# A change to a kernel

A Trainium2 kernel in Tile. Each change is traced through the code before it is run; then its result is given, and at the end why.

## The inputs

The reference program's inputs, by name, type and shape:

~~~text
x: float32 [32, 96, 56, 56]
L0_conv_w1: float32 [576, 96, 1, 1]
L0_conv_g1: float32 [576]
L0_conv_b1: float32 [576]
L0_conv_m1: float32 [576]
L0_conv_v1: float32 [576]
L0_conv_w2: float32 [576, 1, 3, 3]
L0_conv_g2: float32 [576]
L0_conv_b2: float32 [576]
L0_conv_m2: float32 [576]
L0_conv_v2: float32 [576]
L0_conv_se_w1: float32 [24, 576, 1, 1]
L0_conv_se_b1: float32 [24]
L0_conv_se_w2: float32 [576, 24, 1, 1]
L0_conv_se_b2: float32 [576]
L0_conv_w3: float32 [96, 576, 1, 1]
L0_conv_g3: float32 [96]
L0_conv_b3: float32 [96]
L0_conv_m3: float32 [96]
L0_conv_v3: float32 [96]
L1_conv_ln_g: float32 [2, 96]
L1_conv_ln_b: float32 [2, 96]
L1_conv_in_w: float32 [2, 96, 384]
L1_conv_conv_w: float32 [2, 192, 4]
L1_conv_conv_b: float32 [2, 192]
L1_conv_xproj_w: float32 [2, 192, 38]
L1_conv_dt_w: float32 [2, 6, 192]
L1_conv_dt_b: float32 [2, 192]
L1_conv_A_log: float32 [2, 192, 16]
L1_conv_Dp: float32 [2, 192]
L1_conv_out_w: float32 [2, 192, 96]
L1_conv_gp_w: float32 [96, 96]
L1_conv_gp_b: float32 [96]
L1_conv_fus_w: float32 [96, 192]
L1_conv_fus_b: float32 [96]
L1_conv_bn_g: float32 [96]
L1_conv_bn_b: float32 [96]
~~~

## The kernel

This version passes the check below. Parts that the changes do not touch are left out, as marked.

~~~python
from contextlib import ExitStack
import numpy as np
import concourse.bass as bass
import concourse.tile as tile
from concourse import bass_isa, mybir
from concourse._compat import with_exitstack
from concourse.masks import make_identity
F32 = mybir.dt.float32
AF = mybir.ActivationFunctionType
ALU = mybir.AluOpType
AX = mybir.AxisListType
PSUM = bass.MemoryType.PSUM
DRAM = bass.MemoryType.DRAM
EPS = 1e-5
B, C, H, W = 32, 96, 56, 56
L = H * W
HID, RED = 576, 24
NCT = 5
CTP = [128, 128, 128, 128, 64]
NL, NS, DIN, RANK, KC = 2, 16, 192, 6, 4
LC = 784
HB = LC // 2
NQ = L // LC
RB = HB // W
DG = 8
DB, SN = 32, 4
SG = NS // SN
NB = DIN // 64
NT = 2 * NB * SG
TK = 112
NK = LC // TK
# ... lines 32 to 38 left out
def conv_mamba_kernel(ctx, tc, a, out):
    nc = tc.nc
    v, s, g, pe, sp = nc.vector, nc.scalar, nc.gpsimd, nc.tensor, nc.sync
    const = ctx.enter_context(tc.tile_pool(name="const", bufs=1))
    dram = ctx.enter_context(tc.tile_pool(name="dram", bufs=1, space=DRAM))
    def halves(ap):
        return ap.rearrange("p (a l) -> p a l", a=2)
    x1d = [dram.tile([C, L], F32, name=f"x1d{b}", tag=f"x1d{b}") for b in range(B)]
    pred = [dram.tile([C, L], F32, name=f"pred{b}", tag=f"pred{b}") for b in range(B)]
    def load(name, shape):
        t = const.tile(list(shape), F32, name=name, tag=name)
        sp.dma_start(t, a[name])
        return t
    cp = load("cp", [C, NCP])
    epsc = const.tile([128, 1], F32, name="epsc", tag="epsc")
    v.memset(epsc, EPS)
    gpw = load("gpw", [C, C])
    fusw = load("fusw", [C, 2, C])
    g2 = const.tile([C, B], F32, name="g2", tag="g2")
    stats = const.tile([C, B * NQ * 2, 6], F32, name="stats", tag="stats")
    def bn_fold(pool, gam, bet, mean, var, p, n, name):
        inv = pool.tile([p, n], F32, name=f"inv{name}", tag=f"inv{name}")
        sh = pool.tile([p, n], F32, name=f"sh{name}", tag=f"sh{name}")
        s.activation(inv, var, AF.Sqrt, bias=epsc[:p])
# ... lines 63 to 67 left out
    with ExitStack() as ph:
        wts = ph.enter_context(tc.tile_pool(name="l0w", bufs=1))
        small = ph.enter_context(tc.tile_pool(name="l0s", bufs=2))
        xin = ph.enter_context(tc.tile_pool(name="l0x", bufs=3))
        hp3 = ph.enter_context(tc.tile_pool(name="l0hp", bufs=1))
        hid = ph.enter_context(tc.tile_pool(name="l0h", bufs=6))
        xo = ph.enter_context(tc.tile_pool(name="l0o", bufs=2))
        sps = ph.enter_context(tc.tile_pool(name="l0ps", bufs=2, space=PSUM))
        mm = ph.enter_context(tc.tile_pool(name="mm", bufs=3, space=PSUM))
        def banks(name):
            return mm.tile([128, 2, 512], F32, name=name, tag="mm")
        def loadw(name, shape):
            t = wts.tile(list(shape), F32, name=name, tag=name)
            sp.dma_start(t, a[name])
            return t
        hp = loadw("hp", [128, NCT, NHP])
        w1 = loadw("w1", [C, HID])
        w3 = loadw("w3", [128, NCT, C])
        sew1 = loadw("sew1", [128, NCT, RED])
        sew2 = loadw("sew2", [RED, NCT, 128])
        seb1 = loadw("seb1", [RED, 1])
        def fake_quant(w, p, shape, name):
            mx = small.tile([p, 1], F32, name=f"mx{name}", tag=f"mx{name}", bufs=1)
            sc = small.tile([p, 1], F32, name=f"sc{name}", tag=f"sc{name}", bufs=1)
            rs = small.tile([p, 1], F32, name=f"rs{name}", tag=f"rs{name}", bufs=1)
            q = small.tile([p, *shape], F32, name=f"q{name}", tag=f"q{name}", bufs=1)
            axis = AX.X if len(shape) == 1 else AX.XY
            v.tensor_reduce(mx, w, axis, ALU.max, apply_absolute_value=True)
            g.partition_all_reduce(sc, mx, p, bass_isa.ReduceOp.max)
            v.tensor_scalar(sc, sc, 1.0 / 127.0, None, ALU.mult)
            v.reciprocal(rs, sc)
            v.tensor_scalar(q, w, rs, None, ALU.mult)
            v.tensor_scalar(q, q, ROUND, ROUND, ALU.add, ALU.subtract)
            v.tensor_scalar(q, q, sc, None, ALU.mult)
# ... lines 102 to 106 left out
        inv1, sh1 = bn_fold(wts, hp[:, :, G1], hp[:, :, B1], hp[:, :, M1], hp[:, :, V1], 128, NCT, "1")
        inv2, sh2 = bn_fold(wts, hp[:, :, G2], hp[:, :, B2], hp[:, :, M2], hp[:, :, V2], 128, NCT, "2")
        inv3, sh3 = bn_fold(wts, cp[:, G3 : G3 + 1], cp[:, B3 : B3 + 1], cp[:, M3 : M3 + 1], cp[:, V3 : V3 + 1], C, 1, "3")
        ident = wts.tile([128, 128], F32, name="ident", tag="ident")
        make_identity(nc, ident)
        diag = {}
        for ct in sorted({ct for ct, _ in PE_HALVES}):
            d = wts.tile([128, 9, 128], F32, name=f"diag{ct}", tag=f"diag{ct}")
            for k in range(9):
                v.tensor_scalar(d[:, k, :], ident, hp[:, ct, TAP + k : TAP + k + 1], None, ALU.mult)
# ... lines 117 to 119 left out
        for i in range(NHB):
            t = hp3.tile([128, H + 2, W + 2], F32, name=f"hpad{i}", tag=f"hpad{i}")
            v.memset(t, 0.0)
            hpad.append(t)
        xs, h2s, pools = {}, {}, {}
        def load_x(b):
            xs[b] = xin.tile([C, L], F32, name=f"x{b}", tag="x")
            sp.dma_start(xs[b], a["x"][b])
        def expand(n):
            b, ct = divmod(n, NCT)
            p, hb = CTP[ct], hpad[n % NHB]
            for q in range(NQ):
                ps = banks(f"c1_{n}_{q}")
                for k in range(2):
                    c0 = q * LC + k * HB
                    pe.matmul(ps[:p, k, :HB], w1[:, ct * 128 : ct * 128 + p], xs[b][:, c0 : c0 + HB], start=True, stop=True)
                r0 = 1 + q * 2 * RB
                s.activation(
                    hb[:p, r0 : r0 + 2 * RB, 1 : W + 1].rearrange("p (a r) w -> p a r w", a=2),
                    ps[:p, :, :HB].rearrange("p a (r w) -> p a r w", w=W),
                    AF.Silu, bias=sh1[:p, ct : ct + 1], scale=inv1[:p, ct : ct + 1],
                )
        def depthwise(n):
            b, ct = divmod(n, NCT)
# ... lines 144 to 146 left out
            if ct == 0:
                pools[b] = small.tile([128, NCT, 4], F32, name=f"pool{b}", tag="pool", bufs=3)
            bias, scale = sh2[:p, ct : ct + 1], inv2[:p, ct : ct + 1]
            for half in range(2):
                c0 = half * (L // 2)
                if (ct, half) in PE_HALVES:
                    for q in range(NQ // 2):
                        ps = banks(f"dw_{n}_{half}_{q}")
                        for k in range(2):
                            r0 = half * (H // 2) + (2 * q + k) * RB
                            for t in range(9):
                                dy, dx = divmod(t, 3)
                                pe.matmul(
                                    ps[:p, k, :HB], diag[ct][:p, t, :p],
                                    hb[:p, r0 + dy : r0 + dy + RB, dx : dx + W],
                                    start=t == 0, stop=t == 8,
                                )
                        cq = c0 + q * LC
                        s.activation(halves(h2[:p, cq : cq + LC]), ps[:p, :, :HB], AF.Silu, bias=bias, scale=scale)
                else:
                    r0 = half * (H // 2)
                    acc = h2[:p, c0 : c0 + L // 2]
                    acc3 = acc.rearrange("p (r w) -> p r w", w=W)
                    for t in range(9):
                        dy, dx = divmod(t, 3)
                        src = hb[:p, r0 + dy : r0 + dy + H // 2, dx : dx + W]
                        tap = hp[:p, ct, TAP + t : TAP + t + 1]
                        if t == 0:
                            v.tensor_scalar(acc3, src, tap, None, ALU.mult)
                        else:
                            v.scalar_tensor_tensor(acc3, src, tap, acc3, ALU.mult, ALU.add)
                    s.activation(acc, acc, AF.Silu, bias=bias, scale=scale)
                v.tensor_reduce(pools[b][:p, ct, half : half + 1], h2[:p, c0 : c0 + L // 2], AX.X, ALU.add)
        def project(b):
            pool = pools.pop(b)
            hsum = small.tile([128, NCT], F32, name=f"hsum{b}", tag="hsum")
            for ct in range(NCT):
                p = CTP[ct]
                v.tensor_add(hsum[:p, ct : ct + 1], pool[:p, ct, 0:1], pool[:p, ct, 1:2])
            p1 = sps.tile([128, 512], F32, name=f"se1_{b}", tag="sps")
            for ct in range(NCT):
                p = CTP[ct]
                pe.matmul(p1[:RED, 0:1], sew1[:p, ct, :], hsum[:p, ct : ct + 1], start=ct == 0, stop=ct == NCT - 1)
            s1 = small.tile([RED, 1], F32, name=f"s1_{b}", tag="s1")
            s.activation(s1, p1[:RED, 0:1], AF.Silu, bias=seb1, scale=1.0 / L)
            p2 = sps.tile([128, 512], F32, name=f"se2_{b}", tag="sps")
            for ct in range(NCT):
                pe.matmul(p2[:, ct : ct + 1], sew2[:, ct, :], s1, start=True, stop=True)
            gate = small.tile([128, NCT], F32, name=f"gate{b}", tag="gate")
            v.tensor_add(gate, hp[:, :, SEB2], p2[:, :NCT])
            s.activation(gate, gate, AF.Sigmoid)
            w3s = small.tile([128, NCT, C], F32, name=f"w3s{b}", tag="w3s")
            for ct in range(NCT):
                v.tensor_scalar(w3s[:, ct, :], w3[:, ct, :], gate[:, ct : ct + 1], None, ALU.mult)
            xsum = small.tile([C, NQ], F32, name=f"xsum{b}", tag="xsum")
            for q in range(NQ):
                ps = banks(f"c3_{b}_{q}")
                for k in range(2):
                    c0 = q * LC + k * HB
                    for ct in range(NCT):
                        p = CTP[ct]
                        pe.matmul(
                            ps[:C, k, :HB], w3s[:p, ct, :], h2s[b * NCT + ct][:p, c0 : c0 + HB],
                            start=ct == 0, stop=ct == NCT - 1,
                        )
                x1 = xo.tile([C, LC], F32, name=f"x1_{b}_{q}", tag="x1")
                s.activation(halves(x1), ps[:C, :, :HB], AF.Identity, bias=sh3, scale=inv3)
                g.tensor_add(x1, x1, xs[b][:, q * LC : (q + 1) * LC])
                v.tensor_reduce(xsum[:, q : q + 1], x1, AX.X, ALU.add)
                sp.dma_start(x1d[b][:, q * LC : (q + 1) * LC], x1)
            xm = small.tile([C, 1], F32, name=f"xmean{b}", tag="xmean")
            v.tensor_reduce(xm, xsum, AX.X, ALU.add)
            p3 = sps.tile([128, 512], F32, name=f"gp1_{b}", tag="sps")
            pe.matmul(p3[:C, 0:1], gpw, xm, start=True, stop=True)
            gp = small.tile([C, 1], F32, name=f"gp{b}", tag="gp")
            s.activation(gp, p3[:C, 0:1], AF.Relu, bias=cp[:, GPB : GPB + 1], scale=1.0 / L)
            p4 = sps.tile([128, 512], F32, name=f"gp2_{b}", tag="sps")
            pe.matmul(p4[:C, 0:1], fusw[:, 1, :], gp, start=True, stop=True)
            s.activation(g2[:, b : b + 1], p4[:C, 0:1], AF.Identity, bias=cp[:, FUSB : FUSB + 1])
            xs.pop(b)
            for ct in range(NCT):
                h2s.pop(b * NCT + ct)
        load_x(0)
        load_x(1)
        expand(0)
        for n in range(B * NCT):
            if n + 1 < B * NCT:
                expand(n + 1)
            depthwise(n)
            b, ct = divmod(n, NCT)
            if ct == 0 and b > 0:
                project(b - 1)
            if ct == 0 and b > 0 and b + 1 < B:
                load_x(b + 1)
# ... lines 241 to 253 stand in the diff
            return pp.tile([128, 512], F32, name=name, tag="p")
        def wt(shape, tag, bufs, n):
# ... lines 256 to 266 stand in the diff
        v.tensor_reduce(rel, eye.rearrange("p (m s) -> p m s", s=SN), AX.X, ALU.add)
        def pieces():
            for m in range(DIN // DB):
                hc, c0 = divmod(m * DB, C)
                for h in range(2):
                    r0 = h * 64 + m % 2 * DB
                    yield slice(r0, r0 + DB), m // 2, h, slice(c0, c0 + DB), hc
        outw = wts.tile([128, NL, NB, C], F32, name="outw", tag="outwb")
        dp = wts.tile([128, NL, NB, 2], F32, name="dp", tag="dpb")
# ... lines 276 to 283 stand in the diff
        for j in range(SG):
            for m in range(DB // DG):
                pe.matmul(
                    ps[m * 32 : m * 32 + 32, j * NL * 2 * NB : (j + 1) * NL * 2 * NB], move[:, j].rearrange("p d s -> p (d s)"),
                    araw[:, :, m :: DB // DG], start=True, stop=True,
                )
        s.activation(acol, ps[:, : SG * NL * 2 * NB].rearrange("p (j i t) -> p j i t", j=SG, i=NL), AF.Exp)
# ... lines 291 to 299 stand in the diff
            pe.matmul(ps[: C + 1, : 2 * DIN], lnb[:, i, :], inw[:, i, :], start=True, stop=True)
            v.tensor_copy(inx[C : C + 1, i, :], ps[C : C + 1, :DIN])
            v.tensor_copy(wz[C : C + 1, i, :], ps[C : C + 1, DIN : 2 * DIN])
            gain = cp[:, LNG + i : LNG + i + 1]
            v.tensor_scalar(inx[:C, i, :], inw[:, i, :DIN], gain, None, ALU.mult)
            v.tensor_scalar(wz[:C, i, :], inw[:, i, DIN:], gain, None, ALU.mult)
            for h in range(2):
                cols = slice(h * C, h * C + C)
                ps, pb = bank(f"cw_{i}_{h}"), bank(f"cb_{i}_{h}")
                for o in range(KC + 1):
                    to = ps[: C + 1, o * C : o * C + C] if o < KC else pb[: C + 1, :C]
                    pe.matmul(to, dpc[:, i, h, o : o + 1].to_broadcast([C, C + 1]), eye[:C, :C], start=True, stop=True)
                v.tensor_mul(
                    wx[:, i, :, cols], ps[: C + 1, : KC * C].rearrange("p (o m) -> p o m", o=KC),
                    inx[:, i, cols].unsqueeze(1).to_broadcast([C + 1, KC, C]),
                )
                last_tap = wx[C : C + 1, i, KC - 1, cols]
                v.tensor_add(last_tap, last_tap, pb[C : C + 1, :C])
        wbc = wts.tile([128, NL, NB, 2, 2 * NS], F32, name="wbc", tag="wbc")
        g.memset(wbc, 0.0)
        wd = wts.tile([128, NL, NB, NB, 128], F32, name="wd", tag="wd")
        g.memset(wd, 0.0)
# ... lines 322 to 329 stand in the diff
                pe.matmul(ps[:RANK, i * C : i * C + C], xpw[:, i, h, :RANK], eye[:C, :C], start=True, stop=True)
            v.tensor_copy(xdt[:, :, h * C : h * C + C], ps[:RANK, : NL * C].rearrange("p (i m) -> p i m", i=NL))
            ps = bank(f"outt_{h}")
            pe.matmul(ps[:C, :C], oww[:, NL - 1, h, :], eye[:C, :C], start=True, stop=True)
            v.tensor_copy(outt[:, h * C : h * C + C], ps[:C, :C])
        for i in range(NL):
            for k in range(NB):
                ps = bank(f"wd_{i}_{k}")
                for h in range(2):
                    r = slice(h * 64, h * 64 + 64)
                    pe.matmul(ps[r, :DIN], xdt[:, i, k * 64 : k * 64 + 64], dtw[:, i, :], start=True, stop=True)
                    v.tensor_copy(wd[r, i, k, :, r], ps[r, :DIN].rearrange("p (k m) -> p k m", k=NB))
                v.tensor_scalar(dd[:, i, k, :], eye, dp[:, i, k, 1:2], None, ALU.mult)
        for k in range(NB):
            ps = bank(f"wf_{k}")
            for h in range(2):
                r = slice(h * 64, h * 64 + 64)
                pe.matmul(ps[r, :C], outt[:, k * 64 : k * 64 + 64], fusw[:, 0, :], start=True, stop=True)
            v.tensor_copy(outw[:, NL - 1, k, :], ps[:, :C])
        state = [wts.tile([128, NT], F32, name=f"state{i}", tag=f"state{i}") for i in range(NL)]
        xns = [[wts.tile([C + 1, KC - 1 + LC], F32, name=f"xn{i}{m}", tag=f"xn{i}{m}") for m in range(2)] for i in range(NL)]
# ... lines 351 to 494 stand in the diff
        def fetch(at):
            n, t = divmod(at, NT)
            if n >= len(units):
                return
            k, j, p = place(t)
            d = data[n]
            if j == 0:
                for tag in ("delta", "u"):
                    to = d[tag, k, p] = wt([128, LC], f"{tag}b", 4, f"{n}_{t}")
                    c0 = DB * (2 * k + p)
                    sp.dma_start(to, d[tag][c0 : c0 + DB, :].unsqueeze(1).to_broadcast([DB, SN, LC]))
            if k == 0 and p == 0:
                for m, tag in enumerate("BC"):
                    to = d[tag, j] = wt([128, LC], tag, 5, f"{n}_{t}")
                    c0 = m * NS + j * SN
                    sp.dma_start(to, d["bc"][c0 : c0 + SN, :].unsqueeze(0).to_broadcast([DB, SN, LC]))
        bxs, das, hhs, hcs, yps = {}, {}, {}, {}, {}
        def decay(at):
            n, t = divmod(at, NT)
            i, d = units[n][1], data[n]
            k, j, p = place(t)
            da = das[at] = dpool.tile([128, 1024], F32, name=f"da_{at}", tag="da")
            s.activation(da[:, :LC], d["delta", k, p], AF.Exp, scale=acol[:, j, i, 2 * k + p : 2 * k + p + 1])
            bx = bxs[at] = wt([128, LC], "bx", 3, at)
            v.tensor_mul(bx, d["u", k, p], d["B", j])
        def scan(at):
            n, t = divmod(at, NT)
            (c, i), d = units[n], data[n]
            k, j, p = place(t)
            hh = hhs[at] = wt([128, LC], "hh", 3, at)
            v.tensor_tensor_scan(
                hh, das.pop(at)[:, :LC], bxs.pop(at), state[i][:, t : t + 1] if c % NQ else 0.0, ALU.mult, ALU.add
            )
            hc = hcs[at] = wt([128, LC], "hc", 4, at)
            g.tensor_mul(hc, hh, d["C", j])
        def save(at):
            n, t = divmod(at, NT)
            c, i = units[n]
            hh = hhs.pop(at)
            if c % NQ + 1 < NQ:
                s.copy(state[i][:, t : t + 1], hh[:, LC - 1 : LC])
        def reduce(at):
            n, t = divmod(at, NT)
            i, d = units[n][1], data[n]
            k, j, p = place(t)
            if j == 0 and p == 0:
                yps[k] = ypool.tile([128, 512], F32, name=f"y_{n}_{k}", tag="y")
                pe.matmul(yps[k][:, :HB], dd[:, i, k, :], d["xc"][:, k, :], start=True, stop=False, skip_group_check=True)
            hc = hcs.pop(at)
            for h in range(2):
                r0 = h * 64 + p * DB
                pe.matmul(
# ... lines 547 to 591 stand in the diff
        mv = one.tile([C, 2], F32, name="mv", tag="mv")
        v.bn_aggr(mv, stats.rearrange("p n k -> p (n k)"))
        inv, sh = bn_fold(one, cp[:, BNG : BNG + 1], cp[:, BNB : BNB + 1], mv[:, 0:1], mv[:, 1:2], C, 1, "bn")
        for b in range(B):
            pre = last.tile([C, L], F32, name=f"lp{b}", tag="lp")
            res = last.tile([C, L], F32, name=f"lr{b}", tag="lr")
            sp.dma_start(pre, pred[b])
            sp.dma_start(res, x1d[b])
            s.activation(pre, pre, AF.Identity, bias=sh, scale=inv)
            v.tensor_add(res, res, pre)
            sp.dma_start(out[b], res)
def _layout(inp):
    f = {k: np.asarray(x) for k, x in inp.items()}
    l0 = {k[len("L0_conv_"):]: x for k, x in f.items() if k.startswith("L0_conv_")}
    l1 = {k[len("L1_conv_"):]: x for k, x in f.items() if k.startswith("L1_conv_")}
    def tiles(x):
        x = x.reshape(HID, -1)
        x = np.concatenate([x, np.zeros((NCT * 128 - HID, x.shape[1]), x.dtype)])
        return x.reshape(NCT, 128, -1).transpose(1, 0, 2)
    hidden = ["g1", "b1", "m1", "v1", "g2", "b2", "m2", "v2", "se_b2", "w2"]
    chans = [l0[k] for k in ("g3", "b3", "m3", "v3")] + [l1[k] for k in ("gp_b", "fus_b", "bn_g", "bn_b")]
    din = np.concatenate([l1["conv_w"]] + [l1[k][:, :, None] for k in ("conv_b", "dt_b", "Dp")], axis=2)
    at = np.arange(128)
    sel = np.zeros((C, NT // 2, 128), np.float32)
    for j in range(NT // 2):
        sel[DG * j + at % DG, j, at] = 1.0
    arrays = {
        "x": f["x"].reshape(B, C, L),
        "hp": np.concatenate([tiles(l0[k]) for k in hidden], axis=2),
        "w1": l0["w1"].reshape(HID, C).T,
        "w3": tiles(l0["w3"].reshape(C, HID).T),
        "sew1": tiles(l0["se_w1"].reshape(RED, HID).T),
        "sew2": tiles(l0["se_w2"]).transpose(2, 1, 0),
        "seb1": l0["se_b1"][:, None],
        "cp": np.concatenate([np.stack(chans, axis=1), l1["ln_g"].T, l1["ln_b"].T], axis=1),
        "gpw": l1["gp_w"].T,
        "fusw": l1["fus_w"].reshape(C, 2, C).transpose(2, 1, 0),
        "inw": l1["in_w"].transpose(1, 0, 2),
        "xpw": l1["xproj_w"].reshape(NL, 2, C, -1).transpose(2, 0, 1, 3),
        "dtw": l1["dt_w"].transpose(1, 0, 2),
        "outw": l1["out_w"].reshape(NL, 2, C, C).transpose(2, 0, 1, 3),
        "dp": din.reshape(NL, 2, C, -1).transpose(2, 0, 1, 3),
        "acol": l1["A_log"].reshape(NL, NT, DG, NS).transpose(3, 2, 0, 1).reshape(128, NL, NT),
        "cen": np.eye(C, dtype=np.float32) - np.float32(1.0 / C),
        "mean1": np.full((C, 1), 1.0 / C, np.float32),
        "eyek": np.eye(TK, dtype=np.float32),
        "sel": sel,
        "rel": sel.transpose(2, 1, 0),
    }
    return {k: np.ascontiguousarray(x) for k, x in arrays.items()}
def kernel(**inputs):
    import concourse.bacc as _bacc
    from concourse.bass_utils import run_bass_kernel_spmd as _run
    nc = _bacc.Bacc("TRN2", target_bir_lowering=False, num_devices=1)
    arrays, aps = {}, {}
    for name, x in _layout(inputs).items():
        arrays[f"in_{name}_dram"] = x
        aps[name] = nc.dram_tensor(f"in_{name}_dram", x.shape, mybir.dt.from_np(x.dtype), kind="ExternalInput").ap()
    out = nc.dram_tensor("out_0_dram", (B, C, L), F32, kind="ExternalOutput").ap()
    with tile.TileContext(nc) as tc:
        conv_mamba_kernel(tc, aps, out)
    r = _run(nc, [arrays], core_ids=[0])
    return r.results[0]["out_0_dram"].reshape(B, C, H, W)
~~~

## The check

Each version is built for the chip and then run in the instruction-level simulator with its race detector on. The run must end, and the outputs must be finite and agree with the reference within bounds. A version can fail by a data race, a semaphore race, a deadlock, NaN or inf, wrong values, a read of memory that it has not written, or a refusal by the build. The simulator fills memory that was never written with NaN and refuses most reads of bytes that still belong to an earlier tile. Tile gives a tile its slot at its first write; tiles of one tag take their slots in the order in which the code first writes them, while other ready work may be reordered; a deadlock over slots is found when the kernel is built.

## Change 1, to the kernel above

~~~diff
--- before.py
+++ after.py
@@ -241,13 +241,14 @@
         project(B - 1)
     with ExitStack() as ph:
         wts = ph.enter_context(tc.tile_pool(name="l1w", bufs=1))
-        work = ph.enter_context(tc.tile_pool(name="l1", bufs=1))
         dpool = ph.enter_context(tc.tile_pool(name="l1da", bufs=2, space=PSUM))
         ypool = ph.enter_context(tc.tile_pool(name="l1y", bufs=1, space=PSUM))
         pp = ph.enter_context(tc.tile_pool(name="l1p", bufs=3, space=PSUM))
         udram = ph.enter_context(tc.tile_pool(name="l1u", bufs=3, space=DRAM))
-        def loadw(name, shape):
-            t = wts.tile(list(shape), F32, name=name, tag=name)
+        init = ExitStack()
+        once = init.enter_context(tc.tile_pool(name="l1i", bufs=1))
+        def loadw(name, shape, pool=wts):
+            t = pool.tile(list(shape), F32, name=name, tag=name)
             sp.dma_start(t, a[name])
             return t
         def bank(name):
@@ -256,11 +257,11 @@
             return work.tile(shape, F32, name=f"{tag}_{n}", tag=tag, bufs=bufs)
         cen = loadw("cen", [C, C])
         mean1 = loadw("mean1", [C, 1])
-        inw = loadw("inw", [C, NL, 2 * DIN])
-        dtw = loadw("dtw", [RANK, NL, DIN])
-        xpw = loadw("xpw", [C, NL, 2, RANK + 2 * NS])
-        oww = loadw("outw", [C, NL, 2, C])
-        dpc = loadw("dp", [C, NL, 2, KC + 3])
+        inw = loadw("inw", [C, NL, 2 * DIN], once)
+        dtw = loadw("dtw", [RANK, NL, DIN], once)
+        xpw = loadw("xpw", [C, NL, 2, RANK + 2 * NS], once)
+        oww = loadw("outw", [C, NL, 2, C], once)
+        dpc = loadw("dp", [C, NL, 2, KC + 3], once)
         eye = wts.tile([128, 128], F32, name="eye", tag="eye")
         make_identity(nc, eye)
         rel = wts.tile([128, DB], F32, name="rel", tag="rel")
@@ -276,8 +277,8 @@
         for to, k, h, src, hc in pieces():
             sp.dma_start(outw[to, :, k, :], a["outw"][src, :, hc, :])
             sp.dma_start(dp[to, :, k, :], a["dp"][src, :, hc, KC + 1 : KC + 3])
-        araw = loadw("acol", [128, NL, NT])
-        move = wts.tile([128, SG, DG, SN], F32, name="move", tag="move")
+        araw = loadw("acol", [128, NL, NT], once)
+        move = once.tile([128, SG, DG, SN], F32, name="move", tag="move")
         v.tensor_copy(move, eye.rearrange("p (j s d) -> p j d s", j=SG, s=SN))
         acol = wts.tile([128, SG, NL, 2 * NB], F32, name="acol", tag="acolb")
         ps = bank("acol")
@@ -291,9 +292,9 @@
         v.tensor_scalar(acol, acol, -1.0, None, ALU.mult)
         wz = wts.tile([C + 1, NL, DIN], F32, name="wz", tag="wz")
         wx = wts.tile([C + 1, NL, KC, DIN], F32, name="wx", tag="wx")
-        lnb = wts.tile([C, NL, C + 1], F32, name="lnb", tag="lnb")
+        lnb = once.tile([C, NL, C + 1], F32, name="lnb", tag="lnb")
         v.memset(lnb, 0.0)
-        inx = wts.tile([C + 1, NL, DIN], F32, name="inx", tag="inx")
+        inx = once.tile([C + 1, NL, DIN], F32, name="inx", tag="inx")
         for i in range(NL):
             v.tensor_copy(lnb[:, i, C : C + 1], cp[:, LNB + i : LNB + i + 1])
             ps = bank(f"lnb_{i}")
@@ -322,8 +323,8 @@
         dd = wts.tile([128, NL, NB, 128], F32, name="dd", tag="dd")
         for to, k, h, src, hc in pieces():
             sp.dma_start(wbc[to, :, k, h, :], a["xpw"][src, :, hc, RANK:])
-        xdt = wts.tile([RANK, NL, DIN], F32, name="xdt", tag="xdt")
-        outt = wts.tile([C, DIN], F32, name="outt", tag="outt")
+        xdt = once.tile([RANK, NL, DIN], F32, name="xdt", tag="xdt")
+        outt = once.tile([C, DIN], F32, name="outt", tag="outt")
         for h in range(2):
             ps = bank(f"xdt_{h}")
             for i in range(NL):
@@ -351,144 +352,168 @@
         for i in range(NL):
             for m in range(2):
                 g.memset(xns[i][m][C : C + 1, :], 1.0)
+        init.close()
+        work = ph.enter_context(tc.tile_pool(name="l1", bufs=1))
         MAIN = "natural_log_exp_and_others"
+        nch = B * NQ
+        units = [(0, 0), (1, 0)]
+        for c in range(2, nch):
+            units += [(c, 0), (c - 2, 1)]
+        units += [(nch - 2, 1), (nch - 1, 1)]
+        data = [{} for _ in units]
         seqs = {}
-        def prepare(n, c, i, d):
+        def burst(banks, to, func, bias=None):
+            for k, ps in enumerate(banks):
+                s.activation(to[:, k, :], ps[:, :HB], func, bias=0.0 if bias is None else bias(k))
+            s.preload_act_table_set(MAIN)
+        def cols(h):
+            return slice(h * HB, h * HB + HB)
+        def prepare(n):
+            c, i = units[n]
             b, q = divmod(c, NQ)
-            if i == 0:
-                seq = seqs[c, 0] = wt([C, LC], "seq0", 2, n)
-                sp.dma_start(seq, x1d[b][:, q * LC : (q + 1) * LC])
-                yield
-            seq = seqs[c, i]
-            xm = wt([C, LC], "xm", 1, n)
-            sq = wt([C, LC], "sq", 1, n)
-            for h in range(2):
-                ps = bank(f"cen_{n}_{h}")
-                cols = slice(h * HB, h * HB + HB)
-                pe.matmul(ps[:C, :HB], cen, seq[:, cols], start=True, stop=True)
-                s.copy(xm[:, cols], ps[:C, :HB])
-                s.activation(sq[:, cols], ps[:C, :HB], AF.Square)
-                yield
-            ps = bank(f"var_{n}")
-            for k in range(NK):
-                pe.matmul(ps[:TK, k : k + 1], sq[:, k * TK : (k + 1) * TK], mean1, start=True, stop=True)
-            va = wt([TK, NK], "va", 1, n)
-            rs = wt([TK, NK], "rs", 1, n)
-            s.activation(va, ps[:TK, :NK], AF.Identity, bias=epsc[:TK])
-            s.activation(rs, va, AF.Ln)
-            s.activation(rs, rs, AF.Exp, scale=-0.5)
-            yield
-            nw = wt([TK, NK], "nw", 1, n)
-            g.tensor_mul(nw, rs, rs)
-            g.tensor_mul(nw, nw, va)
-            g.tensor_scalar(nw, nw, -0.5, 1.5, ALU.mult, ALU.add)
-            g.tensor_mul(rs, rs, nw)
-            xn = d["xn"] = xns[i][c % 2]
-            if q == 0:
-                g.memset(xn[:, : KC - 1], 0.0)
-            else:
-                s.copy(xn[:, : KC - 1], xns[i][(c - 1) % 2][:, LC:])
-            yield
-            for h in range(2):
-                ps = bank(f"rstd_{n}_{h}")
+            d = data[n]
+            def load():
+                if i == 0:
+                    seqs[c, 0] = wt([C, LC], "seq0", 2, n)
+                    sp.dma_start(seqs[c, 0], x1d[b][:, q * LC : (q + 1) * LC])
+            def center():
+                d["cen"] = [bank(f"cen_{n}_{h}") for h in range(2)]
+                for h in range(2):
+                    pe.matmul(d["cen"][h][:C, :HB], cen, seqs[c, i][:, cols(h)], start=True, stop=True)
+            def square(h):
+                if h == 0:
+                    d["xm"] = wt([C, LC], "xm", 1, n)
+                    d["sq"] = wt([C, LC], "sq", 1, n)
+                ps = d["cen"][h]
+                s.copy(d["xm"][:, cols(h)], ps[:C, :HB])
+                s.activation(d["sq"][:, cols(h)], ps[:C, :HB], AF.Square)
+            def variance():
+                ps = d["var"] = bank(f"var_{n}")
                 for k in range(NK):
-                    lo, hi = max(k * TK, h * HB), min((k + 1) * TK, h * HB + HB)
-                    if lo < hi:
-                        pe.matmul(
-                            ps[:C, lo - h * HB : hi - h * HB], rs[:, k : k + 1].to_broadcast([TK, C]),
-                            eye[:TK, lo - k * TK : hi - k * TK], start=True, stop=True,
-                        )
-                cols = slice(h * HB, h * HB + HB)
-                v.tensor_mul(xn[:C, KC - 1 + h * HB : KC - 1 + h * HB + HB], xm[:, cols], ps[:C, :HB])
-                yield
-            def into_halves(ps, weights, shift):
-                for j, (w, o) in enumerate(zip(weights, shift)):
+                    pe.matmul(ps[:TK, k : k + 1], d["sq"][:, k * TK : (k + 1) * TK], mean1, start=True, stop=True)
+            def root():
+                va = d["va"] = wt([TK, NK], "va", 1, n)
+                rs = d["rs"] = wt([TK, NK], "rs", 1, n)
+                s.activation(va, d["var"][:TK, :NK], AF.Identity, bias=epsc[:TK])
+                s.activation(rs, va, AF.Ln)
+                s.activation(rs, rs, AF.Exp, scale=-0.5)
+                xn = d["xn"] = xns[i][c % 2]
+                if q > 0:
+                    s.copy(xn[:, : KC - 1], xns[i][(c - 1) % 2][:, LC:])
+            def newton():
+                va, rs = d["va"], d["rs"]
+                nw = wt([TK, NK], "nw", 1, n)
+                g.tensor_mul(nw, rs, rs)
+                g.tensor_mul(nw, nw, va)
+                g.tensor_scalar(nw, nw, -0.5, 1.5, ALU.mult, ALU.add)
+                g.tensor_mul(rs, rs, nw)
+                if q == 0:
+                    g.memset(d["xn"][:, : KC - 1], 0.0)
+            def spread_root():
+                d["rstd"] = [bank(f"rstd_{n}_{h}") for h in range(2)]
+                for h in range(2):
+                    for k in range(NK):
+                        lo, hi = max(k * TK, h * HB), min((k + 1) * TK, h * HB + HB)
+                        if lo < hi:
+                            pe.matmul(
+                                d["rstd"][h][:C, lo - h * HB : hi - h * HB], d["rs"][:, k : k + 1].to_broadcast([TK, C]),
+                                eye[:TK, lo - k * TK : hi - k * TK], start=True, stop=True,
+                            )
+            def normalise():
+                for h in range(2):
+                    to = d["xn"][:C, KC - 1 + h * HB : KC - 1 + h * HB + HB]
+                    v.tensor_mul(to, d["xm"][:, cols(h)], d["rstd"][h][:C, :HB])
+            def conv(k, taps):
+                if taps[0] == 0:
+                    d["xs", k] = bank(f"xs_{n}_{k}")
+                ps = d["xs", k]
+                for o in taps:
                     for h in range(2):
                         pe.matmul(
-                            ps[h * 64 : h * 64 + 64, :HB], w, xn[:, o + h * HB : o + h * HB + HB],
-                            start=j == 0, stop=j == len(weights) - 1,
+                            ps[h * 64 : h * 64 + 64, :HB], wx[:, i, o, k * 64 : k * 64 + 64],
+                            d["xn"][:, o + h * HB : o + h * HB + HB], start=o == 0, stop=o == KC - 1,
                         )
-            def burst(banks, to, func, bias=None):
-                for k, ps in enumerate(banks):
-                    s.activation(to[:, k, :], ps[:, :HB], func, bias=0.0 if bias is None else bias(k))
-                s.preload_act_table_set(MAIN)
-            banks = []
-            for k in range(NB):
-                banks.append(bank(f"xs_{n}_{k}"))
-                m = slice(k * 64, k * 64 + 64)
-                into_halves(banks[-1], [wx[:, i, o, m] for o in range(KC)], range(KC))
-                yield
-            xc = d["xc"] = wt([128, NB, HB], "xc", 2, n)
-            burst(banks, xc, AF.Silu)
-            yield
-            banks = []
-            for k in range(NB):
-                banks.append(bank(f"z_{n}_{k}"))
-                into_halves(banks[-1], [wz[:, i, k * 64 : k * 64 + 64]], [KC - 1])
-            yield
-            z = d["z"] = wt([128, NB, HB], "z", 2, n)
-            burst(banks, z, AF.Silu)
-            yield
-            ps = bank(f"bc_{n}")
-            for k in range(NB):
-                pe.matmul(ps[:64, :HB], wbc[:, i, k].rearrange("p h m -> p (h m)"), xc[:, k, :], start=k == 0, stop=k == NB - 1)
-            bc = wt([64, HB], "bc", 1, n)
-            s.copy(bc, ps[:64, :HB])
-            bcd = d["bc"] = udram.tile([2 * NS, LC], F32, name=f"bcd_{n}", tag="bcd")
-            for h in range(2):
-                sp.dma_start(bcd[:, h * HB : h * HB + HB], bc[h * 32 : h * 32 + 32, :])
-            yield
-            banks = []
-            for m in range(NB):
-                banks.append(bank(f"dt_{n}_{m}"))
+            def silu_conv():
+                d["xc"] = wt([128, NB, HB], "xc", 2, n)
+                burst([d["xs", k] for k in range(NB)], d["xc"], AF.Silu)
+            def gate(k):
+                ps = d["zp", k] = bank(f"z_{n}_{k}")
+                for h in range(2):
+                    pe.matmul(
+                        ps[h * 64 : h * 64 + 64, :HB], wz[:, i, k * 64 : k * 64 + 64],
+                        d["xn"][:, KC - 1 + h * HB : KC - 1 + h * HB + HB], start=True, stop=True,
+                    )
+            def silu_gate():
+                d["z"] = wt([128, NB, HB], "z", 3, n)
+                burst([d["zp", k] for k in range(NB)], d["z"], AF.Silu)
+            def project_bc():
+                ps = d["bcp"] = bank(f"bc_{n}")
                 for k in range(NB):
-                    pe.matmul(banks[-1][:, :HB], wd[:, i, k, m, :], xc[:, k, :], start=k == 0, stop=k == NB - 1)
-                yield
-            delta = wt([128, NB, HB], "delta", 1, n)
-            burst(banks, delta, AF.Softplus, lambda k: dp[:, i, k, 0:1])
-            yield
+                    pe.matmul(ps[:64, :HB], wbc[:, i, k].rearrange("p h m -> p (h m)"), d["xc"][:, k, :], start=k == 0, stop=k == NB - 1)
+            def store_bc():
+                bc = wt([64, HB], "bc", 1, n)
+                s.copy(bc, d["bcp"][:64, :HB])
+                d["bc"] = udram.tile([2 * NS, LC], F32, name=f"bcd_{n}", tag="bcd")
+                for h in range(2):
+                    sp.dma_start(d["bc"][:, cols(h)], bc[h * 32 : h * 32 + 32, :])
+            def project_dt(m):
+                ps = d["dt", m] = bank(f"dt_{n}_{m}")
+                for k in range(NB):
+                    pe.matmul(ps[:, :HB], wd[:, i, k, m, :], d["xc"][:, k, :], start=k == 0, stop=k == NB - 1)
             def spread(tag, t):
                 to = d[tag] = udram.tile([DIN, LC], F32, name=f"{tag}d_{n}", tag=f"{tag}d")
                 for h in range(2):
-                    sp.dma_start(
-                        to[:, h * HB : h * HB + HB].rearrange("(k m) l -> m k l", k=NB), t[h * 64 : h * 64 + 64]
-                    )
-            u = wt([128, NB, HB], "u", 1, n)
-            v.tensor_mul(u, delta, xc)
-            spread("delta", delta)
-            spread("u", u)
-            yield
-        def finish(n, c, i, d):
+                    sp.dma_start(to[:, cols(h)].rearrange("(k m) l -> m k l", k=NB), t[h * 64 : h * 64 + 64])
+            def softplus():
+                d["dl"] = wt([128, NB, HB], "delta", 1, n)
+                burst([d["dt", k] for k in range(NB)], d["dl"], AF.Softplus, lambda k: dp[:, i, k, 0:1])
+                spread("delta", d["dl"])
+            def input_u():
+                u = wt([128, NB, HB], "u", 1, n)
+                v.tensor_mul(u, d["dl"], d["xc"])
+                spread("u", u)
+            return [
+                (3, load), (7, center), (8, lambda: square(0)), (9, lambda: square(1)), (10, variance), (11, root),
+                (12, newton), (15, spread_root), (16, normalise),
+                (17, lambda: conv(0, (0, 1))), (18, lambda: conv(0, (2, 3))),
+                (19, lambda: conv(1, (0, 1))), (20, lambda: conv(1, (2, 3))),
+                (21, lambda: conv(2, (0, 1))), (22, lambda: conv(2, (2, 3))),
+                (23, silu_conv), (24, lambda: gate(0)), (24, lambda: gate(1)), (25, lambda: gate(2)),
+                (26, silu_gate), (26, project_bc), (27, store_bc),
+                (33, lambda: project_dt(0)), (35, lambda: project_dt(1)), (36, lambda: project_dt(2)),
+                (38, softplus), (39, input_u),
+            ]
+        def finish(n):
+            c, i = units[n]
             b, q = divmod(c, NQ)
-            y = d["y"]
-            old = seqs.pop((c, i))
-            through = eye[:C, :C] if i + 1 < NL else fusw[:, 0, :]
-            banks = [bank(f"o_{n}_{h}") for h in range(2)]
-            for h in range(2):
-                pe.matmul(banks[h][:C, :HB], through, old[:, h * HB : h * HB + HB], start=True, stop=False)
-            for k in range(NB):
-                for h in range(2):
-                    r = slice(h * 64, h * 64 + 64)
-                    pe.matmul(banks[h][:C, :HB], outw[r, i, k, :], y[r, k, :], start=False, stop=k == NB - 1)
-            if i + 1 < NL:
-                seq = seqs[c, i + 1] = wt([C, LC], f"seq{i + 1}", 2, n)
-                for h in range(2):
-                    s.copy(seq[:, h * HB : h * HB + HB], banks[h][:C, :HB])
-                return
-            pre = wt([C, LC], "pre", 2, n)
-            for h in range(2):
-                s.activation(pre[:, h * HB : h * HB + HB], banks[h][:C, :HB], AF.Identity, bias=g2[:, b : b + 1])
-            yield
-            for h in range(2):
-                v.bn_stats(stats[:, 2 * c + h, :], pre[:, h * HB : h * HB + HB])
-            sp.dma_start(pred[b][:, q * LC : (q + 1) * LC], pre)
-        nch = B * NQ
-        units = [(0, 0)]
-        for c in range(1, nch):
-            units += [(c, 0), (c - 1, 1)]
-        units.append((nch - 1, 1))
-        data = [{} for _ in units]
-        AHEAD, LAG = 6, 3
+            d = data[n]
+            def project():
+                old = seqs.pop((c, i))
+                through = eye[:C, :C] if i + 1 < NL else fusw[:, 0, :]
+                banks = d["o"] = [bank(f"o_{n}_{h}") for h in range(2)]
+                for h in range(2):
+                    pe.matmul(banks[h][:C, :HB], through, old[:, cols(h)], start=True, stop=False)
+                for k in range(NB):
+                    for h in range(2):
+                        r = slice(h * 64, h * 64 + 64)
+                        pe.matmul(banks[h][:C, :HB], outw[r, i, k, :], d["y"][r, k, :], start=False, stop=k == NB - 1)
+            def store():
+                if i + 1 < NL:
+                    seq = seqs[c, i + 1] = wt([C, LC], f"seq{i + 1}", 3, n)
+                    for h in range(2):
+                        s.copy(seq[:, cols(h)], d["o"][h][:C, :HB])
+                    return
+                d["pre"] = wt([C, LC], "pre", 2, n)
+                for h in range(2):
+                    s.activation(d["pre"][:, cols(h)], d["o"][h][:C, :HB], AF.Identity, bias=g2[:, b : b + 1])
+            def count():
+                if i + 1 == NL:
+                    for h in range(2):
+                        v.bn_stats(stats[:, 2 * c + h, :], d["pre"][:, cols(h)])
+                    sp.dma_start(pred[b][:, q * LC : (q + 1) * LC], d["pre"])
+                data[n] = {}
+            return [(5, project), (6, store), (7, count)]
+        AHEAD, LAG = 6, 4
         def place(t):
             k, r = divmod(t, 2 * SG)
             return k, r // 2, r % 2
@@ -547,45 +572,39 @@
                     yps[k][r0 : r0 + DB, :HB], rel, hc[:, h * HB : h * HB + HB],
                     start=False, stop=j == SG - 1, skip_group_check=True,
                 )
+        def gated(at):
+            n, t = divmod(at, NT)
+            k, j, p = place(t)
             if j == SG - 1 and p == 1:
+                d = data[n]
                 if k == 0:
                     d["y"] = wt([128, NB, HB], "y", 2, n)
                 v.tensor_mul(d["y"][:, k, :], d["z"][:, k, :], yps.pop(k)[:, :HB])
+        total = len(units) * NT
+        todo = {}
+        for n in range(len(units)):
+            for t, step in prepare(n):
+                todo.setdefault((n - 2) * NT + t, []).append(step)
+            for t, step in finish(n):
+                todo.setdefault((n + 1) * NT + t, []).append(step)
         s.preload_act_table_set(MAIN)
         with tc.manual_schedule():
-            for _ in prepare(0, *units[0], data[0]):
-                pass
-            for at in range(AHEAD):
-                fetch(at)
-            total = len(units) * NT
-            tail = nxt = iter(())
-            for at in range(total + LAG):
+            for at in range(min(todo), total + NT):
                 n, t = divmod(at, NT)
-                if at < total:
-                    if t == 0:
-                        nxt = prepare(n + 1, *units[n + 1], data[n + 1]) if n + 1 < len(units) else iter(())
+                if 0 <= at < total:
                     decay(at)
-                if 1 <= at <= total:
+                if 0 <= at - LAG - 1 < total:
+                    gated(at - LAG - 1)
+                if 0 <= at - 1 < total:
                     scan(at - 1)
-                if 2 <= at < total + 2:
+                if 0 <= at - 2 < total:
                     save(at - 2)
-                if at >= LAG:
+                if 0 <= at - LAG < total:
                     reduce(at - LAG)
-                    m, r = divmod(at - LAG, NT)
-                    if r == NT - 1:
-                        tail = finish(m, *units[m], data[m])
-                if at >= total:
-                    continue
-                if t in (LAG, LAG + 1):
-                    next(tail, None)
-                elif t > LAG + 1:
-                    next(nxt, None)
-                if t == NT - AHEAD - 1:
-                    for _ in nxt:
-                        pass
-                fetch(at + AHEAD)
-            for _ in tail:
-                pass
+                for step in todo.get(at, ()):
+                    step()
+                if 0 <= at + AHEAD:
+                    fetch(at + AHEAD)
     with ExitStack() as ph:
         last = ph.enter_context(tc.tile_pool(name="last", bufs=3))
         one = ph.enter_context(tc.tile_pool(name="last1", bufs=1))
~~~

### Trace

1. Hunks in order.
- Hunk 1: `work` is no longer opened first; a pool `once` ("l1i") opens under `init`; `loadw` takes a pool.
- Hunks 2 to 5: `inw`, `dtw`, `xpw`, `oww`, `dpc`, `araw`, `move`, `lnb`, `inx`, `xdt`, `outt` move to `once`.
- Hunk 6: `init.close()`, then `work` opens; `units` lags layer 1 by two chunks; `prepare` and `finish` become lists of timed steps; "z" and "seq1" go to 3 slots; `LAG` becomes 4. Tag "p" (3 banks), the DRAM tags and `xns` are touched.
- Hunk 7: the gating multiply moves to `gated`; the loop runs `todo` from `min(todo)`.

2. Are `once` tiles read after `init.close()`? The steps read `cen`, `mean1`, `eye`, `wx`, `wz`, `wbc`, `wd`, `dp`, `dd`, `outw`, `acol`, `rel`, all in `wts`. None is in `once`.

3. Timing. NT = 24. For unit n, a prepare step t runs at 24n−48+t and a finish step at 24n+24+t. Units: 0 = (0,0), 1 = (1,0), 2 = (2,0), 3 = (0,1), 4 = (3,0), 5 = (1,1). In general (c,0) is unit 2c−2 for c ≥ 2, and (c,1) is 2c+3. The last two are 254 = (126,1) and 255 = (127,1). The final step is at 256·24+7, inside `range(..., total + NT)`.

4. Is each name written before it is read?
- `seqs[0,1]`: `store` of unit 0 at 30; `center` of unit 3 at 24+7 = 31.
- `seqs[127,1]`: unit 252 stores at 6078; unit 255 centers at 6072+7 = 6079.
- `d["delta"]` at 24n−10, `d["u"]` at 24n−9, `d["bc"]` at 24n−21; the first `fetch` of unit n is at 24n−6.
- The last `gated` of unit n runs at 24n+23+5 = 24n+28, and `project` reads `d["y"]` at 24n+29.
- `data[n] = {}` at 24n+31 follows every use.

Every writer precedes its reader.

5. The single "y" bank. For k = 0, `reduce` of t = 7 runs in trip 11. In trip 12, `gated(7)` stands before `reduce(8)`, which writes the next "y" tile. The read comes first, so the slot is free.

6. Halo and state. In `root`, `s.copy(xn[:, : KC - 1], xns[i][(c - 1) % 2][:, LC:])` needs `normalise` of (c−1, i). For unit 1, `root` is at −24+11 = −13 and unit 0 normalises at −32. For unit 255, unit 254 normalises 19 trips earlier.
`xns[0][0]` is last read by unit 0's `gate(2)` at −23 and rewritten by unit 2 at 11 or later. For adjacent units of one layer, `save` of (n,t) runs at +2 and `scan` of (n+1,t) at +25. Both orders hold.

7. Tag "p", by phase (trip mod 24), with unit A in steps 3 to 23, B in steps 24 to 39, and F finishing.
- Phase 23: `silu_conv` frees the three xs banks.
- Phase 0: zp0, zp1. Phase 1: zp2.
- Phase 2: `silu_gate` is issued before `project_bc`, so bc takes a freed bank; it is read at phase 3.
- Phase 5: `o_0`, `o_1`, read at phase 6.
- Phase 7: cen0, cen1. Phase 8 reads cen0.
- Phase 9: B's entry was appended first, so dt0 takes the third bank, then `square(1)` frees cen1.
- Phase 10: var; live are dt0 and var.
- Phase 11: dt1 makes three, then `root` frees var.
- Phase 12: dt2 makes three again. Phase 14: `softplus` frees all.
- Phase 15: two rstd banks, read at 16. Phases 17, 19, 21: xs0 to xs2.

The peak is 3 of 3, and each reader is issued before the write that needs its bank.

8. "xc" (2 slots) and "z" (3 slots). `xc` of unit n is written at 24n−25. Its last read is `reduce` t = 16 at 24n+20, since `input_u` is at 24n−9. Unit n+2 writes at 24n+23, three trips later.
`z` is written at 24n−22 and last read at 24n+28; unit n+3 writes at 24n+50. Both fit.

9. "seq1" (3 slots). Chunk c is written at 24(2c−1)+6 and read by `project` at 24(2c+4)+5. Writes fall at 30, 54, 78, 126 for chunks 0 to 3. Does chunk 3 find a slot? Chunk 0 is released by unit 3's `project` at 101, before 126. Chunk 4 writes at 174, and chunk 1 is released at 149. Three slots suffice.

10. "seq0", `wt([C, LC], "seq0", 2, n)`. The writer is `load` at 24n−45; the last reader is `through, old[:, cols(h)]` in `project` at 24n+29.
- Steady state: (c,0) is released at 24n+29 and (c+2,0), unit n+4, loads at 24n+51. This fits.
- Start: unit 0 loads at −45, unit 1 at −21, unit 2 = (2,0) at 3. Unit 0's tile is last read at 29.

At trip 3 both slots are held, so the third load waits for `project` of unit 0. Can that `project` run first? TensorE gets `center` of unit 2 at trip 7, which reads `seqs[2,0]`. The Trainium skill, "PSUM — Partial Sum Buffer", states that matmuls start and complete in program order, and the loop is emitted under `tc.manual_schedule()`.

The cycle also holds without that order. `project` at 29 first-writes `o_0_0` of tag "p". Tiles of one tag are first written in code order, so `o_0_0` comes after `cen_2_0` (trip 7). The chain is: the load of `seqs[2,0]` needs a "seq0" slot; both holders are released only by `project` of unit 0 (29) or unit 1 (53); those need "p" tiles ordered behind `cen_2_0`; and `cen_2_0` needs the load. The old order had (0,1) between layer-0 units, whereas the new one starts with three in a row. This is a deadlock over slots on every schedule.

11. Remaining places.
- "pre" (2 slots) lives from 24n+30 to 24n+31.
- "delta" and "u" (1 slot each) are read within a trip or two by `input_u` and `spread`.
- The DRAM tags are last fetched at about 24n+11, before unit n+3 writes at 24n+51.
- `conv` keeps `start=o == 0` with the halves on partitions 0–63 and 64–127, which are different quadrants.
- PSUM: 2×2 + 1 + 3 = 8 banks, unchanged.
- SBUF: "z" adds 4704 bytes and "seq1" 3136 bytes per partition, while `once` returns more than that (`inw`, `oww`, `inx`, `araw`, `lnb`, `dtw`, `xdt` alone exceed 9 KiB).

12. Weighing. Data order, PSUM pressure and the other tags close by count. The two-slot "seq0" tag must hold three live tiles from trip 3 to trip 29, and its release depends on work ordered behind the blocked load. The cycle is certain and would be reported when the kernel is built, before any numerical fault could show. The forecast is a deadlock.

Verdict before the run: it deadlocks (chance of passing: 4 in 100).

### Result

The version deadlocked.

~~~text
DeadlockException: Deadlock detected!
Tile seq0_2_13301 (needed by I-13302, InstDMACopy from kernel.py::378) is waiting for a slot of tag 'seq0' of pool 'l1' (bufs=2); all of that tag's slots are held by seq0_0_13022, seq0_1_13120.
If the tiles on a line above must be live at the same time, raise bufs= for their tag or give some of them another tag.
  line 670, in kernel: with tile.TileContext(nc) as tc:
~~~

## Trying a fix

Step 10 found this: `seq0_2_13301` is unit 2's tile, loaded at trip 3, while units 0 and 1 hold `seq0_0_13022` and `seq0_1_13120` until trips 29 and 53. The new `units` order makes three tiles live together, so tag "seq0" needs three slots.

~~~diff
--- before.py
+++ after.py
@@ -375,5 +375,5 @@
             def load():
                 if i == 0:
-                    seqs[c, 0] = wt([C, LC], "seq0", 2, n)
+                    seqs[c, 0] = wt([C, LC], "seq0", 3, n)
                     sp.dma_start(seqs[c, 0], x1d[b][:, q * LC : (q + 1) * LC])
             def center():
~~~

Unit 2 takes the third slot at trip 3. Unit 4 loads at 51, after unit 0's release at 29; unit 6 loads at 99, after 53. The slot costs 3136 bytes per partition, making 10976 with "z" and "seq1"; the tiles moved to `once` return 12184. The recounted "hc", "p", "seq1" and "B" slots also fit. A second fault hidden behind this one remains the smaller risk. Chance of passing: 90 in 100.

The patched version passed the check.

The run confirms that a third "seq0" slot ends the deadlock with the new `units` order, `LAG` and step times all kept, and it showed no second fault; the patched version was not run on a chip. The patch cures the deadlock itself and adds no order. The new `units` order alone does not make three tiles live: with the old load and read trips, unit 2 would load at 29, after unit 0's last read at 27. The earlier load, at 24n−45, is needed as well. It gives up 3136 bytes per partition and no part of the change.

## Why change 1 failed

The deciding rule comes from the check: tiles of one tag are first written in code order, and a deadlock over slots is found when the kernel is built. Before the change, `units += [(c, 0), (c - 1, 1)]` and a `prepare` one unit ahead protected two slots. A layer-0 unit n ≥ 1 loaded its "seq0" tile at trip 24n−19, and the tile of every layer-0 unit was last read at 24n+27, so (0,0) finished at 27, before (2,0), then unit 3, loaded at 53.

On a chip. The build stops while the instructions are being ordered, so no program exists and nothing reaches a chip.

The trace in hindsight. Step 10 decided it, and the run with a third slot agrees.

Step 11 gives the three DRAM tags one pair of trips, the latest fetch and the earliest write. That is a safe bound, not each tag's own trips: "bc" is last fetched at 24n and written by unit n+3 at 24n+51, while "delta" and "u" are last fetched at 24n+11 and written at 24n+62 and 24n+63.

Step 6 is false on the last read of `xns[0][0]`: `root` of unit 1 copies its tail at −13, after `gate(2)` of unit 0 at −23, though still before the rewrite at 11. In step 9 the write formula 24(2c−1)+6 holds only for c ≥ 2; the listed trips 30, 54, 78 and 126 are right. Its read formula 24(2c+4)+5 holds only for c ≤ 125: chunks 126 and 127 are units 254 and 255, read at 6125 and 6149. In step 1, `work` was opened second, after `wts`. Step 12 says that the other tags close by count, yet no step counts "hc": with `LAG` = 4, trip T writes the tile of T−1 while those of T−4 to T−2 are still to be read, 4 of 4 slots.

The trace named no second fault; the patched version keeps the "p", "z" and "seq1" slot counts and the step times of step 7, and it passed.

To carry over. When a change reorders pipeline units or moves a load earlier, count the live tiles of each tag from first write to last read in the opening trips as well as in the steady state, and compare the peak with `bufs`. Where the peak is larger, see whether the work that releases a slot is ordered behind the write that waits for it: then it deadlocks, otherwise the write only waits.
